# A change to a kernel

A Trainium2 kernel in raw Bass. Each change is traced through the code before it is run; then its result is given, and at the end why.

## The inputs

From the reference program:

~~~python
kernel_name = 'mk_adaln_attn_ffn_d1_seqx_r4_ed4c62'
~~~

The reference program's inputs, by name, type and shape:

~~~text
x: float32 [128, 64, 1024]
itok_B_0_15: int32 [128]
L0_cond_weights: float32 [16, 64, 64]
L0_attn_Wqkv: float32 [1024, 768]
L0_attn_bqkv: float32 [768]
L0_attn_Wo: float32 [256, 1024]
L0_attn_bo: float32 [1024]
L0_cond2_weight: float32 [16, 1024, 1024]
L0_ffn_W: float32 [1024, 1024]
L0_ffn_b: float32 [1024]
L0_ffn_A: float32 [64, 1024]
L0_ffn_B: float32 [1024, 64]
L0_ffn_gate_w: float32 [4, 1024]
L0_ffn_gate_b: float32 [4]
~~~

## The kernel

This version passes the check below. Parts that the changes do not touch are left out, as marked.

~~~python
from contextlib import ExitStack
import concourse.bass as bass
from concourse import mybir
F32, F16, I32 = mybir.dt.float32, mybir.dt.float16, mybir.dt.int32
ALU = mybir.AluOpType
ACT = mybir.ActivationFunctionType
AX = mybir.AxisListType
P = 128
S = 64
T = 1024
K = T // P
DH = 256
NC = 16
R = 64
RANKS = (8, 16, 32, 64)
G4 = len(RANKS)
RG = R + G4
BT = K * S
PT2 = 2 * BT
GR = 2 * PT2
RING = 4
PART = 2
STAGE = 2
UNIT = PART * T
TS = 4
PIECES = ((0, T), (T, T + T // 2), (T + T // 2, 2 * T))
NPC = len(PIECES)
SX = 16.0
SZ = 4.0
SC = 16.0
SW = 256.0
SP = 256.0
SU = 32.0
SO = SZ * SU
SQ = SZ * SC
EXP_SCALE = 1.0 / (SQ * SQ * DH ** 0.5)
MASKED = -1.0e30
B_QK, B_V, B_O, B_F, NBIAS = 0, 4, 6, 14, 22
def wait(eng, sem, i, a, b):
    if isinstance(i, int):
        if a * i + b > 0:
            eng.wait_ge(sem, a * i + b)
    else:
        assert a + b > 0, "the first looped step would wait for nothing: peel it"
        eng.wait_ge(sem, a * i + b)
def build(nc, NB, x_in, ids_in, wc_in, wqkv_in, wo_in, w2_in, w_in, ag_in, bl_in, bias_in, gb_in, out, x1, ws):
    NP = NB // 2
    GA = NP // 2
    IA = GA // 2
    NSL, GB, IB = NP, GA, IA
    assert GA % RING == 0 and NB <= P
    HALF, NLOAD = NB // 2, NC + 1
    UNITS_A, UNITS = NC * TS, NC * TS + K // PART
    assert UNITS_A == NP
    FA = 8 * GA
    ctx = ExitStack()
    with ctx:
        def sb(name, shape, dt):
            return ctx.enter_context(nc.sbuf_tensor(name, shape, dt))
        def sem(name):
            return ctx.enter_context(nc.semaphore(name))
        xr = sb("xr", [P, RING * GR], F32)
        stage = sb("stage", [P, STAGE, PART * T], F32)
        w2 = sb("w2", [P, 2, 2 * K * T], F16)
# ... lines 65 to 70 left out
        NQ = 3 * DH
# ... lines 72 to 81 left out
        zh_flat = sb("zh", [P, 2 * NQ], F16)
        zl_flat = sb("zl", [P, 2 * NQ], F16)
        zh = zh_flat[:, :].rearrange("p (r n) -> p r n", r=2)
        zl = zl_flat[:, :].rearrange("p (r n) -> p r n", r=2)
        qkh = sb("qkh", [P, 4, P], F16)
        qkl = sb("qkl", [P, 4, P], F16)
        wcf = sb("wcf", [P, 4, 2 * P], F32)
        wch = sb("wch", [P, 2, 2 * P], F16)
        wcl = sb("wcl", [P, 2, 2 * P], F16)
# ... lines 91 to 122 left out
        bias = sb("bias", [P, NBIAS], F32)
        biasq = sb("biasq", [P, 6], F32)
# ... lines 125 to 129 left out
        def carve(rows_, n):
            taken[0] += n
            assert taken[0] <= 2 * K * P
            return scratch[0:rows_, taken[0] - n:taken[0]]
        idc_i = sb("idc_i", [P, 1], I32)
        idr_i = sb("idr_i", [P, NB], I32)
# ... lines 136 to 150 left out
        iota_e = sb("iota_e", [P, NC], F32)
        place = sb("place", [P, 1], F32)
        per_c = sb("per_c", [NC, 14], F32)
        E_, CNT, ONE, UPTO, USED = (per_c[:, n:n + 1] for n in range(5))
        START = [per_c[:, 5 + n:6 + n] for n in range(2)]
        VALID = [per_c[:, 7 + n:8 + n] for n in range(2)]
        KEY = [per_c[:, 9 + n:10 + n] for n in range(2)]
        AT = [per_c[:, 11 + n:12 + n] for n in range(2)]
        late = sb("late", [1, 2], F32)
        order = sb("order", [1, NB + NSL + 3 * NLOAD + 2], I32)
        SRC, NEED, COND, STREAM, AFTER = 0, NB, NB + NSL, NB + NSL + NLOAD, NB + NSL + 2 * NLOAD
        BEGIN = AFTER + NLOAD
        S_OWN, S_SLOT, S_COUNT, S_UPTO, S_KEYS, S_ROWKEYS, S_SEGMENTS = 3, 10, 11, 12, 23, 24, 40
        bank = [ctx.enter_context(nc.psum_tensor(f"bank{n}", [P, 512], F32)) for n in range(8)]
        zps = [[bank[0], bank[1]], [bank[2], bank[3]]]
        qkps, chps, wops = bank[4], bank[5], [bank[6], bank[7]]
        c2ps, fps, gps, trps = bank[0:4], [bank[4], bank[5]], bank[6], bank[7]
        mtps = trps[:, 0:P].bitcast(F16)
        s_ids, s_bias, s_gb = sem("ids_loaded"), sem("biases_loaded"), sem("gate_bias_loaded")
        s_x_first = sem("x_of_pair_0_loaded")
        s_unit = [sem(f"weight_unit_{n}_loaded") for n in ("even", "odd")]
        s_wuh, s_wul = sem("unit_piece_hi"), sem("unit_piece_lo")
        s_us = [sem(f"weight_unit_{n}_stored") for n in ("even", "odd")]
        s_pt = [sem(f"condition_part{t}_loaded") for t in range(TS)]
        s_wh, s_wl = sem("weight_hi_made"), sem("weight_lo_made")
        s_cst, s_pm0, s_zero = sem("constants_made"), sem("pool_memsets"), sem("zeros_made")
        s_bq = sem("scaled_biases")
        s_sort, s_sp = sem("sort_step"), sem("sort_products")
        s_order = sem("order_ready")
        s_x, s_slots = [sem("x_even_loaded"), sem("x_odd_loaded")], sem("first_slots_loaded")
        s_st = [sem("x1_even_stored"), sem("x1_odd_stored")]
        s_last = sem("x1_last_stored")
        s_out = [sem("out_even_stored"), sem("out_odd_stored")]
        s_wc = [sem(f"mix{n}_loaded") for n in range(4)]
        s_xh, s_xl = sem("x_hi"), sem("x_lo")
        s_z, s_zh, s_zl = sem("z_done"), sem("z_hi"), sem("z_lo")
        s_wch, s_wcl = sem("mix_hi"), sem("mix_lo")
        s_qk, s_qkh, s_qkl = sem("qk_done"), sem("qk_hi"), sem("qk_lo")
        s_s, s_sm, s_e = sem("scores_done"), sem("scores_masked"), sem("exp_done")
        s_r, s_p = sem("sum_inverted"), sem("probs_ready")
# ... lines 191 to 193 left out
        s_fs = sem("ffn_cross_added")
        s_f, s_ft, s_res = sem("out_chunk_done"), sem("residual_biased"), sem("out_chunk_residual")
        s_turn_sp, s_turn_dve, s_turn_pool = sem("sp_turns"), sem("dve_turns"), sem("pool_turns")
        s_c2, s_tt, s_yf = sem("y_set_done"), sem("y_hilo_copied"), sem("y_summed")
# ... lines 198 to 201 left out
        early = w2[:, 0, :].bitcast(F32)
        chunks = []
        for k in range(K):
            chunks.append((wqkv_in[:, k * NQ:(k + 1) * NQ], early[:, k * NQ:(k + 1) * NQ], wq_h[:, k, :], wq_l[:, k, :]))
        for k in range(2):
            for n in range(0, T, T // 2):
                c = slice(n, n + T // 2)
                at = k * T + n
                chunks.append((wo_in[:, at:at + T // 2], early[:, K * NQ + at:K * NQ + at + T // 2],
                               wo_h[:, k, c], wo_l[:, k, c]))
        chunks.append((ag_in.rearrange("p (k n) -> p k n", k=K), late_f[:, 0:K * RG].rearrange("p (k n) -> p k n", k=K),
                       ag[:, :, 0:RG], ag[:, :, RG:2 * RG]))
        chunks.append((bl_in, late_f[:, T:2 * T], bl_h[:, :], bl_l[:, :]))
        NCH = len(chunks)
        s_chunk = [sem(f"chunk{n}_loaded") for n in range(NCH)]
        def unit_halves(q, final):
            if final is not None:
                return [wf[:, h * K * T + final * UNIT:h * K * T + (final + 1) * UNIT] for h in range(2)]
            return [split_w[:, q % 2, h, :] for h in range(2)]
        def group_cols(g, lo=0, n=GR):
            return xr[:, bass.ds((g % RING) * GR + lo, n)]
        def batch_view(i, q, b):
            v = group_cols(2 * i + q // 2, (q % 2) * PT2 + b * BT, BT)
            return v.rearrange("p (k s) -> p k s", k=K)
        def split_view(q, b, half):
            return xs[:, q % 2, :, half * P + b * S:half * P + (b + 1) * S]
        def chunk_view(g, m):
            return group_cols(g).rearrange("p (b k s) -> p b k s", b=4, k=K)[:, :, m, :]
        def group_before(i, u):
            if u == 1:
                return i, 0
            return None if isinstance(i, int) and i == 0 else (i - 1, 1)
        def out_share(q, n, last):
            if last and q >= 2:
                return [] if q == 2 else [2 * n, 2 * n + 1]
            return [4 * (q % 2) + n]
        def x_ready(eng, i, q, phase_b):
            u = (q // 2) % 2
            n = q // 4
            if phase_b and isinstance(i, int) and i == 0 and q < 2:
                eng.wait_ge(s_slots, 64)
            elif phase_b:
                wait(eng, s_x[u], i, 64, 16 * IA + 64 * (n + u))
            elif isinstance(i, int) and i == 0 and q == 0:
                eng.wait_ge(s_x_first, 16)
            else:
                wait(eng, s_x[u], i, 16, 16 * (n + 1))
        block = ctx.enter_context(nc.Block())
        @block.sync
        def _(sp):
            def load_x(i, u):
                sp.dma_start(group_cols(2 * i + u), x_in[bass.ds(2 * i + u, 1), :, :].rearrange("a p n -> (a p) n")
                             ).then_inc(s_x[u], 16)
            def load_mix(i, q):
                n = q % 4
                wait(sp, s_wcl, i, 4, q - 3)
                sp.sem_inc(s_turn_sp, 1)
                for b in range(2):
                    e = sp.value_load(idr_i[0:1, bass.ds(8 * i + 2 * q + b, 1)], min_val=0, max_val=NC - 1)
                    dst = wcf[b * S:(b + 1) * S, n, :].rearrange("p (t d) -> p t d", t=2)[:, :, b * S:(b + 1) * S]
                    src = wc_in[bass.ds(e, 1), :, :, :].rearrange("a c t d -> (a c) t d")
                    sp.dma_start(dst, src).then_inc(s_wc[n], 16)
            def load_chunk(n):
                src, dst, _, _ = chunks[n]
                sp.dma_start(dst, src).then_inc(s_chunk[n], 16)
            def store_x1(i, u):
                wait(sp, s_res, i, 16, 8 * (u + 1))
                sp.sem_inc(s_turn_sp, 1)
                sp.dma_start(x1[bass.ds(4 * (2 * i + u), 4), :, :].rearrange("b p n -> p b n"),
                             group_cols(2 * i + u).rearrange("p (b n) -> p b n", b=4)).then_inc(s_st[u], 16)
            def load_unit(i, q):
                if isinstance(i, int) and 4 * i + q >= UNITS_A:
                    n = 4 * i + q - UNITS_A
                    src = w_in[:, n * UNIT:(n + 1) * UNIT]
                else:
                    src = w2_in[bass.ds(i, 1), :, q * UNIT:(q + 1) * UNIT].rearrange("a p n -> (a p) n")
                sp.dma_start(stage[:, q % 2, :], src).then_inc(s_unit[q % 2], 16)
            def store_unit(i, q):
                dst = ws[bass.ds(i, 1), :, q, :, :].rearrange("a p h n -> (a p) h n")
                sp.dma_start(dst, split_w[:, q % 2, :, :]).then_inc(s_us[q % 2], 16)
            def unit_turn(i, q, load=True):
                wait(sp, s_wul, i, 4 * NPC, NPC * (q - 1))
                sp.sem_inc(s_turn_sp, 1)
                if q < 2:
                    store_unit(i - 1, q + 2)
                else:
                    store_unit(i, q - 2)
                if load:
                    load_unit(i, q)
            def batches(i, u):
                return [sp.value_load(order[0:1, bass.ds(SRC + 4 * (2 * i + u) + b, 1)], min_val=0, max_val=NB - 1)
                        for b in range(4)]
            sp.dma_start(idr_i[:, :], ids_in.to_broadcast([P, NB])).then_inc(s_ids, 16)
            sp.dma_start(idc_i[0:NB, :], ids_in.rearrange("a b -> b a")).then_inc(s_ids, 16)
            sp.dma_start(group_cols(0, 0, PT2), x_in[0, :, 0:PT2]).then_inc(s_x_first, 16)
            for n in range(2):
                load_chunk(n)
            sp.dma_start(bias[:, :], bias_in).then_inc(s_bias, 16)
            for n in range(2, 5):
                load_chunk(n)
            sp.dma_start(group_cols(0, PT2, PT2), x_in[0, :, PT2:GR]).then_inc(s_x[0], 16)
            sp.wait_ge(s_ids, 32)
            sp.wait_ge(s_zero, 1)
            load_chunk(5)
            load_mix(0, 0)
            for n in range(6, K):
                load_chunk(n)
            load_mix(0, 1)
            for n in range(2):
                sp.sem_inc(s_us[n], 16)
            load_unit(0, 0)
            load_x(0, 1)
            load_unit(0, 1)
            for n in range(K, NCH):
                load_chunk(n)
            for h in range(2):
                sp.dma_start(gb[:, h, :], gb_in.to_broadcast([P, G4])).then_inc(s_gb, 16)
            def body(i, first=False, last=False):
                for u in range(2):
                    if not last:
                        wait(sp, s_st[u], i, 16, 0)
                        sp.sem_inc(s_turn_sp, 1)
                        wait(sp, s_x[u], i, 16, 16)
                        sp.sem_inc(s_turn_sp, 1)
                        load_x(i + 1, u)
# ... lines 327 to 344 left out
            sp.wait_ge(s_order, 1)
            seconds = batches(0, 1)
            sp.wait_ge(s_st[0], 16 * (IA - 1))
            body(IA - 1, last=True)
            last_g = group_cols(GA - 1).rearrange("p (b n) -> p b n", b=4)
            for h in range(2):
                sp.wait_ge(s_res, FA - 4 + 4 * h)
                n = slice(h * BT // 2, (h + 1) * BT // 2)
                sp.dma_start(x1[NB - 4:NB, :, n].rearrange("b p n -> p b n"), last_g[:, :, n]).then_inc(s_last, 16)
            def load_slots(i, u, rs):
                for b, r in enumerate(rs):
                    sp.dma_start(group_cols(2 * i + u, b * BT, BT),
                                 x1[bass.ds(r, 1), :, :].rearrange("a p n -> (a p) n")).then_inc(s_x[u], 16)
            def store_out(i, u):
                rs = batches(i, u)
                wait(sp, s_res, i, 16, FA + 8 * (u + 1))
                sp.sem_inc(s_turn_sp, 1)
                for b, r in enumerate(rs):
                    sp.dma_start(out[bass.ds(r, 1), :, :].rearrange("a p n -> (a p) n"),
                                 group_cols(2 * i + u, b * BT, BT)).then_inc(s_out[u], 16)
            sp.wait_ge(s_st[1], 16 * (IA - 1))
            sp.wait_ge(s_st[0], 16 * IA)
# ... lines 367 to 371 left out
            def body_b(i, first=False, last=False):
                for u in range(2):
                    if not last:
                        rs = batches(i + 1, u)
                        wait(sp, s_out[u], i, 64, 0)
                        sp.sem_inc(s_turn_sp, 1)
                        wait(sp, s_x[u], i, 64, 16 * IA + 64 * u)
                        sp.sem_inc(s_turn_sp, 1)
                        load_slots(i + 1, u, rs)
                    if u == 1:
                        store_out(i, 0)
                    elif not first:
                        store_out(i - 1, 1)
            body_b(0, first=True)
            with sp.Fori(1, IB - 1) as i:
                body_b(i)
            body_b(IB - 1, last=True)
            store_out(IB - 1, 1)
            for u in range(2):
                sp.wait_ge(s_out[u], 64 * IB)
        @block.gpsimd
        def _(pool):
            pool.memset(ident[:, :], 0.0).then_inc(s_pm0, 1)
            pool.memset(ones[:, :], 1.0).then_inc(s_pm0, 1)
            pool.memset(ONE, 1.0).then_inc(s_pm0, 1)
            pool.iota(cols[:, 0:1], pattern=[[0, 1]], base=0, channel_multiplier=1,
                      allow_small_or_imprecise_dtypes=True).then_inc(s_cst, 1)
            pool.iota(iota_e[:, :], pattern=[[1, NC]], base=0, channel_multiplier=0,
                      allow_small_or_imprecise_dtypes=True).then_inc(s_cst, 1)
            pool.iota(iota_s[:, :], pattern=[[1, NB]], base=0, channel_multiplier=0,
                      allow_small_or_imprecise_dtypes=True).then_inc(s_cst, 1)
            pool.iota(E_, pattern=[[0, 1]], base=0, channel_multiplier=1,
                      allow_small_or_imprecise_dtypes=True).then_inc(s_cst, 1)
            pool.wait_ge(s_pm0, 3)
            pool.affine_select(out=lower[:, :], in_=ones[:, 0:NB], compare_op=ALU.is_gt, fill=0.0, base=0,
# ... lines 407 to 419 left out
            def link(ins):
                done[0] += 1
                ins.then_inc(s_sort, 1)
                pool.wait_ge(s_sort, done[0])
            def find_segments():
                pool.wait_ge(s_sort, S_UPTO)
                link(pool.tensor_tensor(START[0], UPTO, CNT, ALU.subtract))
                link(pool.tensor_scalar(USED, CNT, 1.0, None, ALU.min))
# ... lines 428 to 436 left out
            def order_segments():
                pool.wait_ge(s_sort, S_ROWKEYS)
                done[0] = S_ROWKEYS
                for u in range(2):
# ... lines 441 to 449 left out
            def write_order():
                pool.wait_ge(s_sort, S_SEGMENTS + 1)
                done[0] = S_SEGMENTS + 1
                n = NB + 4 * NLOAD
# ... lines 454 to 472 left out
            PACE = 8
# ... lines 474 to 490 left out
            def first_slots():
                rs = [pool.value_load(order[0:1, SRC + b:SRC + b + 1], min_val=0, max_val=NB - 1) for b in range(4)]
                begin_even, begin_last = [pool.value_load(order[0:1, BEGIN + n:BEGIN + n + 1], min_val=1,
                                                          max_val=16 * IA + 33) for n in range(2)]
# ... lines 495 to 500 left out
                pool.sem_inc(s_turn_pool, 1)
                for b, r in enumerate(rs):
                    pool.dma_start(group_cols(0, b * BT, BT),
                                   x1[bass.ds(r, 1), :, :].rearrange("a p n -> (a p) n")).then_inc(s_slots, 16)
            pool.wait_ge(s_wl, K + 4)
            pool.wait_ge(s_order, 1)
            load_condition(0)
# ... lines 508 to 513 left out
        def _(act):
            Copy, Iden = ACT.Copy, ACT.Identity
            def x_hi(i, q, phase_b=False):
                x_ready(act, i, q, phase_b)
                for b in range(2):
                    last = nc.scalar.activation(split_view(q, b, 0), batch_view(i, q, b), Copy, scale=SX)
                last.then_inc(s_xh, 1)
            def mix_hi(i, q):
                wait(act, s_wc[q % 4], i, 32, 32 * (q // 4 + 1))
                wait(act, s_u, i, 4, q - 1)
                nc.scalar.activation(wch[:, q % 2, :], wcf[:, q % 4, :], Copy, scale=SC).then_inc(s_wch, 1)
            def chunk_hi(n):
                _, src, hi, _ = chunks[n]
                act.wait_ge(s_chunk[n], 16)
                nc.scalar.activation(hi, src, Copy, scale=SW).then_inc(s_wh, 1)
            x_hi(0, 0)
            for n in range(K):
                chunk_hi(n)
                if n == 5:
                    mix_hi(0, 0)
                if n == 6:
                    x_hi(0, 1)
            def unit_hi(i, q, pieces, final=None):
                for c in pieces:
                    if c == 0:
                        wait(act, s_unit[q % 2], i, 32, 16 * (q // 2) + 16)
                        if final is None:
                            wait(act, s_us[q % 2], i, 32, 16 * (q // 2))
                    lo, hi = PIECES[c]
                    nc.scalar.activation(unit_halves(q, final)[0][:, lo:hi], stage[:, q % 2, lo:hi], Copy,
                                         scale=SW).then_inc(s_wuh, 1)
            def out_chunks(i, u, ms, phase_b=False):
                n0 = FA if phase_b else 0
                b0 = B_F if phase_b else B_O
                for m in ms:
                    x_ready(act, i, 2 * u + 1, phase_b)
                    split = (NP if phase_b else 0) + 2 * u + 2
                    wait(act, s_xl, i, 4, split)
                    ring = chunk_view(2 * i + u, m)
                    nc.scalar.activation(ring, ring, Iden, bias=bias[:, b0 + m:b0 + m + 1]).then_inc(s_ft, 1)
            def z_hi(i, q):
                wait(act, s_z, i, 4, q + 1)
                for h in range(2):
                    e = nc.scalar.activation(zh[:, q % 2, h * 384:(h + 1) * 384], zps[q % 2][h][:, 0:384], Copy,
                                             scale=SZ / (SX * SW))
                e.then_inc(s_zh, 1)
            def a_step(i, q, last=False):
                u, j = q // 2, q % 2
                before = group_before(i, u)
                def oo(n):
                    if before:
                        out_chunks(*before, out_share(q, n, last))
                    elif n % 2 == 1:
                        chunk_hi(K + 2 * q + n // 2)
                end = last and q == 3
                if end:
                    oo(0)
                else:
                    unit_hi(i, q, (0, 1))
                wait(act, s_qk, i, 4, q + 1)
                for c in range(4):
                    e = nc.scalar.activation(qkh[:, c, :], qkps[:, c * P:(c + 1) * P], Iden, bias=biasq[:, c:c + 1])
                e.then_inc(s_qkh, 1)
                if not end:
                    mix_hi(i, q + 1)
                unit_hi(i, q, (0,) if end else (2,))
                oo(1 if end else 0)
                wait(act, s_sm, i, 4, q + 1)
                nc.scalar.activation(ex[:, :], sm[:, :], ACT.Exp, bias=soft[:, 0:1], scale=-1.0,
                                     accum_out=soft[:, 1:2]).then_inc(s_e, 1)
                if not (last and q >= 2):
                    x_hi(i, q + 2)
                oo(2 if end else 1)
                wait(act, s_t, i, 4, q + 1)
                nc.scalar.copy(pth[:, :], chps[:, 0:P]).then_inc(s_pth, 1)
                if end:
                    unit_hi(i, q, (1,))
                oo(3 if end else 2)
                wait(act, s_u, i, 4, q + 1)
                nc.scalar.activation(uh[:, :], chps[:, 0:P], Copy, scale=SU / (SC * SP)).then_inc(s_uh, 1)
                if end:
                    unit_hi(i, q, (2,))
                else:
                    z_hi(i, q + 1)
                    oo(3)
                wait(act, s_o, i, 4, q + 1)
                for c in range(2):
                    e = nc.scalar.activation(oh[:, u, c, j * P:(j + 1) * P], chps[:, c * P:(c + 1) * P], Iden,
                                             bias=biasq[:, 4 + c:5 + c])
                e.then_inc(s_oh, 1)
            def a_body(i, last=False):
                for q in range(4):
                    a_step(i, q, last)
            act.sem_inc(s_last, 1)
            act.wait_ge(s_bias, 16)
            nc.scalar.activation(biasq[:, 0:4], bias[:, B_QK:B_QK + 4], Copy, scale=SQ).then_inc(s_bq, 1)
            nc.scalar.activation(biasq[:, 4:6], bias[:, B_V:B_V + 2], Copy, scale=SO).then_inc(s_bq, 1)
            act.wait_ge(s_bq, 2)
            z_hi(0, 0)
# ... lines 613 to 617 left out
            def y_set(i, q, t):
                wait(act, s_c2, i, 16, 4 * q + t + 1 + TS)
                wait(act, s_yf, i, 16, 4 * q + t - 1)
                src = c2ps[t][:, :].rearrange("p (m h n) -> p m h n", m=2, h=2)
                nc.scalar.activation(tt[:, t % 2, :, :], src[:, :, 1, :], Copy, scale=1.0 / SW).then_inc(s_tt, 1)
                wait(act, s_yf, i, 16, 4 * q + t + 1)
                nc.scalar.copy(yh[:, q // 2, 2 * t:2 * t + 2, (q % 2) * P:(q % 2 + 1) * P], yf[:, t % 2, :, :]
                               ).then_inc(s_yh, 1)
            def gate_copy(i, q):
                wait(act, s_g, i, 4, q + 1)
                wait(act, s_gs, i, 4, q)
                nc.scalar.copy(gt[:, :], gps[:, RG:2 * RG]).then_inc(s_gt, 1)
            def gate_exp(i, u):
                wait(act, s_dd, i, 2, u + 1)
                nc.scalar.activation(ee[:, :, :], dd[:, :, :], ACT.Exp).then_inc(s_ee, 1)
            def middle_copy(i, u):
                wait(act, s_mt, i, 2, u + 1)
                nc.scalar.copy(mT[:, :], mtps).then_inc(s_mT, 1)
# ... lines 636 to 664 left out
            def b_body(i, first=False, last=False):
                for q in range(4):
                    b_step(i, q, first, last)
# ... lines 668 to 677 left out
        def _(dve):
# ... lines 679 to 684 left out
            def link(ins):
                done[0] += 1
                ins.then_inc(s_sort, 1)
                dve.wait_ge(s_sort, done[0])
            def dve_copy(n, dst, src):
                dve.wait_ge(s_sp, n)
                return v.tensor_copy(dst, src)
# ... lines 692 to 707 left out
            def unit_lo(i, q, pieces, final=None):
                for c in pieces:
                    wait(dve, s_wuh, i, 4 * NPC, NPC * q + c + 1)
                    lo, hi = PIECES[c]
                    high, low = unit_halves(q, final)
                    v.scalar_tensor_tensor(out=low[:, lo:hi], in0=stage[:, q % 2, lo:hi], scalar=SW,
                                           in1=high[:, lo:hi], op0=ALU.mult, op1=ALU.subtract).then_inc(s_wul, 1)
            def x_lo(i, q, b, phase_b=False):
                x_ready(dve, i, q, phase_b)
                wait(dve, s_xh, i, 4, (NP if phase_b else 0) + q + 1)
                e = v.scalar_tensor_tensor(out=split_view(q, b, 1), in0=batch_view(i, q, b), scalar=SX,
                                           in1=split_view(q, b, 0), op0=ALU.mult, op1=ALU.subtract)
                if b == 1:
                    e.then_inc(s_xl, 1)
            def mix_lo(i, q):
                wait(dve, s_wch, i, 4, q + 1)
                v.scalar_tensor_tensor(out=wcl[:, q % 2, :], in0=wcf[:, q % 4, :], scalar=SC, in1=wch[:, q % 2, :],
                                       op0=ALU.mult, op1=ALU.subtract).then_inc(s_wcl, 1)
            def chunk_lo(n):
                _, src, hi, lo = chunks[n]
                dve.wait_ge(s_wh, n + 1)
                v.scalar_tensor_tensor(out=lo, in0=src, scalar=SW, in1=hi, op0=ALU.mult,
                                       op1=ALU.subtract).then_inc(s_wl, 1)
            link(dve_copy(1, CNT, trps[0:NC, 0:1]))
            for b in range(2):
                x_lo(0, 0, b)
            for n in range(K):
                chunk_lo(n)
                if n == 0:
                    link(dve_copy(2, UPTO, trps[0:NC, 0:1]))
                if n == 5:
                    mix_lo(0, 0)
                if n == 6:
                    for b in range(2):
                        x_lo(0, 1, b)
            def residual(i, u, ms, phase_b=False):
                n0 = FA if phase_b else 0
                for m in ms:
                    wait(dve, s_ft, i, 16, n0 + 8 * u + m + 1)
                    wait(dve, s_f, i, 16, n0 + 8 * u + m + 1)
                    ring = chunk_view(2 * i + u, m)
                    if phase_b:
                        cross = fps[m % 2][:, 2 * P:4 * P].rearrange("p (b s) -> p b s", b=4)
                        v.scalar_tensor_tensor(out=ring, in0=cross, scalar=1.0 / (SX * SW), in1=ring,
                                               op0=ALU.mult, op1=ALU.add).then_inc(s_fs, 1)
                        wait(dve, s_fs, i, 16, 8 * u + m + 1)
                    src, scale = (fps, 1.0 / (SX * SW)) if phase_b else (wops, 1.0 / (SO * SW))
                    v.scalar_tensor_tensor(out=ring, in0=src[m % 2][:, 0:2 * P].rearrange("p (b s) -> p b s", b=4),
                                           scalar=scale, in1=ring, op0=ALU.mult, op1=ALU.add).then_inc(s_res, 1)
            def z_lo(i, q):
                wait(dve, s_zh, i, 4, q + 1)
                for h in range(2):
                    c = slice(h * 384, (h + 1) * 384)
                    e = v.scalar_tensor_tensor(out=zl[:, q % 2, c], in0=zps[q % 2][h][:, 0:384],
                                               scalar=SZ / (SX * SW), in1=zh[:, q % 2, c], op0=ALU.mult,
                                               op1=ALU.subtract)
                e.then_inc(s_zl, 1)
            def a_step(i, q, last=False):
                u, j = q // 2, q % 2
                before = group_before(i, u)
                def oo(n):
                    if before:
                        residual(*before, out_share(q, n, last))
                    elif n % 2 == 1:
                        chunk_lo(K + 2 * q + n // 2)
                end = last and q == 3
                if end:
                    oo(0)
                else:
                    unit_lo(i, q, (0, 1))
                wait(dve, s_qkh, i, 4, q + 1)
                for c in range(4):
                    e = v.scalar_tensor_tensor(out=qkl[:, c, :], in0=qkps[:, c * P:(c + 1) * P],
                                               scalar=biasq[:, c:c + 1], in1=qkh[:, c, :], op0=ALU.add,
                                               op1=ALU.subtract)
                e.then_inc(s_qkl, 1)
                if end:
                    unit_lo(i, q, (0,))
                else:
                    mix_lo(i, q + 1)
                oo(1 if end else 0)
                wait(dve, s_s, i, 4, q + 1)
                dve.sem_inc(s_turn_dve, 1)
                v.tensor_tensor_reduce(out=sm[:, :], in0=chps[:, 0:P], in1=mask[:, :], scale=-EXP_SCALE,
                                       scalar=3.0e38, op0=ALU.add, op1=ALU.min,
                                       accum_out=soft[:, 0:1]).then_inc(s_sm, 1)
                wait(dve, s_e, i, 4, q + 1)
                v.reciprocal(soft[:, 2:3], soft[:, 1:2]).then_inc(s_r, 1)
                wait(dve, s_r, i, 4, q + 1)
                v.tensor_scalar(pn[:, :], ex[:, :], soft[:, 2:3], SP, ALU.mult, ALU.mult).then_inc(s_p, 1)
                if not end:
                    unit_lo(i, q, (2,))
                if not (last and q >= 2):
                    x_lo(i, q + 2, 0)
                oo(2 if end else 1)
                wait(dve, s_pth, i, 4, q + 1)
                v.tensor_tensor(ptl[:, :], chps[:, 0:P], pth[:, :], ALU.subtract).then_inc(s_ptl, 1)
                if not (last and q >= 2):
                    x_lo(i, q + 2, 1)
                if end:
                    unit_lo(i, q, (1,))
                oo(3 if end else 2)
                wait(dve, s_uh, i, 4, q + 1)
                v.scalar_tensor_tensor(out=ul[:, :], in0=chps[:, 0:P], scalar=SU / (SC * SP), in1=uh[:, :],
                                       op0=ALU.mult, op1=ALU.subtract).then_inc(s_ul, 1)
                if end:
                    unit_lo(i, q, (2,))
                else:
                    z_lo(i, q + 1)
                    oo(3)
                wait(dve, s_oh, i, 4, q + 1)
                for c in range(2):
                    e = v.scalar_tensor_tensor(out=ol[:, u, c, j * P:(j + 1) * P], in0=chps[:, c * P:(c + 1) * P],
                                               scalar=biasq[:, 4 + c:5 + c], in1=oh[:, u, c, j * P:(j + 1) * P],
                                               op0=ALU.add, op1=ALU.subtract)
                e.then_inc(s_ol, 1)
            def a_body(i, last=False):
                for q in range(4):
                    a_step(i, q, last)
            z_lo(0, 0)
            dve_copy(3, row_keys[:, :], trps[0:NC, 0:2 * NC]).then_inc(s_sort, 1)
            a_step(0, 0)
            dve_copy(4, rows[:, :], trps[0:1, 0:NB + 4 * NLOAD + NSL]).then_inc(s_sort, 1)
            for q in range(1, 4):
                a_step(0, q)
# ... lines 833 to 837 left out
            def y_set(i, q, t):
                wait(dve, s_yl, i, 16, 4 * q + t - 1)
                wait(dve, s_tt, i, 16, 4 * q + t + 1)
                src = c2ps[t][:, :].rearrange("p (m h n) -> p m h n", m=2, h=2)
                v.scalar_tensor_tensor(out=yf[:, t % 2, :, :], in0=src[:, :, 0, :], scalar=1.0 / SW, in1=tt[:, t % 2, :, :],
                                       op0=ALU.mult, op1=ALU.add).then_inc(s_yf, 1)
                wait(dve, s_yh, i, 16, 4 * q + t + 1)
                c = slice((q % 2) * P, (q % 2 + 1) * P)
                v.tensor_tensor(yl[:, q // 2, 2 * t:2 * t + 2, c], yf[:, t % 2, :, :], yh[:, q // 2, 2 * t:2 * t + 2, c],
                                ALU.subtract).then_inc(s_yl, 1)
            def gate_sum(i, q):
                wait(dve, s_gt, i, 4, q + 1)
                v.tensor_tensor(gs[:, q % 2, :], gps[:, 0:RG], gt[:, :], ALU.add).then_inc(s_gs, 1)
            STEPS = 12
            def gating(i, u, part):
                n = [0 if part == 1 else 5]
                def link(ins):
                    n[0] += 1
                    ins.then_inc(s_chain, 1)
                    wait(dve, s_chain, i, 2 * STEPS, u * STEPS + n[0])
# ... lines 858 to 920 left out
            def b_body(i, first=False, last=False):
                for q in range(4):
                    b_step(i, q, first, last)
# ... lines 924 to 934 left out
        def _(pe):
            mm = nc.tensor.matmul
            def three(dst, pairs):
                n = len(pairs)
                for k, (ah, al, bh, bl) in enumerate(pairs):
                    mm(dst, ah, bh, start=(k == 0), stop=False)
                    mm(dst, ah, bl, start=False, stop=False)
                    e = mm(dst, al, bh, start=False, stop=(k == n - 1))
                return e
            def sort_counts():
                pe.wait_ge(s_cst, 9)
                pe.wait_ge(s_sort, S_OWN)
                mm(trps[0:NC, 0:1], own[0:NB, :], ones[0:NB, 0:1], start=True, stop=True).then_inc(s_sp, 1)
            def sort_upto():
                pe.wait_ge(s_sort, S_COUNT)
                mm(trps[0:NC, 0:1], tri[:, NC:2 * NC], CNT, start=True, stop=True).then_inc(s_sp, 1)
            def sort_keys():
                pe.wait_ge(s_sort, S_KEYS)
                mm(trps[0:NC, 0:2 * NC], ones[0:NC, 0:NC], diag[:, :], start=True, stop=True).then_inc(s_sp, 1)
            def sort_rows():
                pe.wait_ge(s_sort, S_SEGMENTS)
                mm(trps[0:1, 0:NB], cols[0:NB, 0:1], hot[0:NB, :], start=True, stop=True)
                for r, by in enumerate(((E_, E_), (None, ONE), START, (ONE, ONE))):
                    dst = trps[0:1, NB + r * NLOAD:NB + (r + 1) * NLOAD]
                    for u in range(2):
                        if by[u] is not None:
                            mm(dst, by[u], load_hot[u], start=(u == 0 or by[0] is None), stop=(u == 1))
                dst = trps[0:1, NB + 4 * NLOAD:NB + 4 * NLOAD + NSL]
                for u in range(2):
                    last = mm(dst, ONE, begun[u], start=(u == 0), stop=(u == 1))
                last.then_inc(s_sp, 1)
            def z_part(i, q, ks, start_up=False):
                if ks[0] == 0:
                    wait(pe, s_xl, i, 4, q + 1)
                    wait(pe, s_zl, i, 4, q - 1)
                for k in ks:
                    if start_up:
                        pe.wait_ge(s_wl, k + 1)
                    a, b = xs[:, q % 2, k, 0:P], xs[:, q % 2, k, P:2 * P]
                    for lhs, rhs in ((a, wq_h), (a, wq_l), (b, wq_h)):
                        for h in range(2):
                            e = mm(zps[q % 2][h][:, 0:384], lhs, rhs[:, k, h * 384:(h + 1) * 384],
                                   start=(k == 0 and lhs is a and rhs is wq_h),
                                   stop=(k == K - 1 and lhs is b))
                if ks[-1] == K - 1:
                    e.then_inc(s_z, 1)
            def out_products(i, u, ms):
                wait(pe, s_ol, i, 4, 2 * u + 2)
                for m in ms:
                    wait(pe, s_res, i, 16, 8 * u + m - 1)
                    c = slice(m * P, (m + 1) * P)
                    three(wops[m % 2][:, 0:2 * P],
                          [(wo_h[:, d, c], wo_l[:, d, c], oh[:, u, d, :], ol[:, u, d, :]) for d in range(2)]
                          ).then_inc(s_f, 1)
            def a_step(i, q, last=False):
                u, j = q // 2, q % 2
                more = not (last and q == 3)
                zz = (lambda *ks: z_part(i, q + 1, ks)) if more else (lambda *ks: None)
                r = q % 2
                before = group_before(i, u)
                def oo(n):
                    if before:
                        out_products(*before, out_share(q, n, last))
                zz(0, 1)
                if not more:
                    oo(0)
                wait(pe, s_zl, i, 4, q + 1)
                wait(pe, s_wcl, i, 4, q + 1)
                for c in range(4):
                    d = slice(c * P, (c + 1) * P)
                    e = three(qkps[:, d], [(zh[:, r, d], zl[:, r, d], wch[:, r, 0:P], wcl[:, r, 0:P])])
                e.then_inc(s_qk, 1)
                if not more:
                    pe.wait_ge(s_z, NP)
                    pe.sem_inc(s_c2, TS - 1)
                zz(2, 3)
                oo(0 if more else 1)
                wait(pe, s_qkl, i, 4, q + 1)
                wait(pe, s_ol, i, 4, q)
                three(chps[:, 0:P], [(qkh[:, c, :], qkl[:, c, :], qkh[:, 2 + c, :], qkl[:, 2 + c, :])
                                     for c in range(2)]).then_inc(s_s, 1)
                zz(4, 5)
                oo(1 if more else 2)
                wait(pe, s_p, i, 4, q + 1)
                nc.tensor.transpose(chps[:, 0:P], pn[:, :], ident[:, :]).then_inc(s_t, 1)
                zz(6)
                oo(2 if more else 3)
                wait(pe, s_ptl, i, 4, q + 1)
                three(chps[:, 0:P], [(wch[:, r, P:2 * P], wcl[:, r, P:2 * P], pth[:, :], ptl[:, :])]).then_inc(s_u, 1)
                zz(7)
                if more:
                    oo(3)
                wait(pe, s_ul, i, 4, q + 1)
                for c in range(2):
                    d = slice(2 * DH + c * P, 2 * DH + (c + 1) * P)
                    e = three(chps[:, c * P:(c + 1) * P], [(zh[:, r, d], zl[:, r, d], uh[:, :], ul[:, :])])
                e.then_inc(s_o, 1)
            def a_body(i, last=False):
                for q in range(4):
                    a_step(i, q, last)
            sort_counts()
            sort_upto()
            z_part(0, 0, range(K), start_up=True)
            sort_keys()
            a_step(0, 0)
            sort_rows()
            a_step(0, 1)
            pe.wait_ge(s_wl, K + 4)
            pe.wait_ge(s_sort, S_SEGMENTS + 1)
            a_step(0, 2)
            a_step(0, 3)
            with pe.Fori(1, IA - 1) as i:
                a_body(i)
            a_body(IA - 1, last=True)
            out_products(IA - 1, 1, range(K))
            def cond_set(i, q, t, need):
                pe.wait_ge(s_pt[t], 16 * need)
                wait(pe, s_yf, i, 16, 4 * q + t - 3)
                x_pair = xs[:, q % 2, :, :]
                for m in range(2):
                    y_m = c2ps[t][:, m * 2 * P:(m + 1) * 2 * P]
                    for b in range(2):
                        hi, lo = (w2v[:, b, t, h, :].rearrange("p (k n) -> p k n", k=K) for h in range(2))
                        c = slice(m * P, (m + 1) * P)
                        at = slice(b * S, (b + 1) * S)
                        both = y_m.rearrange("p (l n) -> p l n", l=2)[:, :, at]
                        for k in range(K):
                            x_k = x_pair[:, k, :].rearrange("p (l n) -> p l n", l=2)[:, :, at]
                            mm(both, hi[:, k, c], x_k, start=(k == 0), stop=False)
                        for k in range(K):
                            e = mm(y_m[:, at], lo[:, k, c], x_pair[:, k, at], start=False, stop=(k == K - 1))
                e.then_inc(s_c2, 1)
            def gate(i, q):
                u, c = q // 2, slice((q % 2) * P, (q % 2 + 1) * P)
                wait(pe, s_yl, i, 16, 4 * q + 4)
                wait(pe, s_gs, i, 4, q)
                if isinstance(i, int) and i == 0 and q == 0:
                    pe.wait_ge(s_wl, NCH)
                for k in range(K):
                    mm(gps[:, 0:2 * RG], yh[:, u, k, c], ag[:, k, :], start=(k == 0), stop=False)
                for k in range(K):
                    e = mm(gps[:, 0:RG], yl[:, u, k, c], ag[:, k, 0:RG], start=False, stop=(k == K - 1))
                e.then_inc(s_g, 1)
            def transposes(i, u):
                wait(pe, s_m, i, 4, 2 * u + 2)
                for h in range(2):
                    e = nc.tensor.transpose(mtps[:, h * P:(h + 1) * P], mhl[:, h, :], ident16[:, :])
                e.then_inc(s_mt, 1)
            def ffn_main(i, u, m):
                if isinstance(i, int) and i == 0 and u == 0 and m == 0:
                    pe.wait_ge(s_wul, NPC * UNITS)
                wait(pe, s_res, i, 16, FA + 8 * u + m - 1)
                c = slice(m * P, (m + 1) * P)
                for k in range(K):
                    mm(fps[m % 2][:, :], wf_h[:, k, c], yhl[:, u, k, :], start=(k == 0), stop=False)
                for k in range(K):
                    mm(fps[m % 2][:, 0:2 * P], wf_l[:, k, c], yh[:, u, k, :], start=False, stop=False)
            def ffn_lora(i, u, m):
                wait(pe, s_mT, i, 2, u + 1)
                c = slice(m * P, (m + 1) * P)
                dst = fps[m % 2][:, 0:2 * P]
                mm(dst, bl_h[:, c], mT[:, :], start=False, stop=False)
                mm(dst, bl_l[:, c], mT[:, :], start=False, stop=True).then_inc(s_f, 1)
            def ffn(i, u, ms):
                for m in ms:
                    ffn_main(i, u, m)
                    ffn_lora(i, u, m)
# ... lines 1102 to 1118 left out
            def b_body(i, first=False):
                for q in range(4):
                    b_step(i, q, first)
            pe.wait_ge(s_order, 1)
            pe.wait_ge(s_res, FA)
            pe.sem_inc(s_c2, 1)
            for i in range(IB):
# ... lines 1126 to 1133 left out
def kernel(x, itok_B_0_15, L0_cond_weights, L0_attn_Wqkv, L0_attn_bqkv, L0_attn_Wo, L0_attn_bo, L0_cond2_weight,
# ... lines 1135 to 1140 left out
    NB = x.shape[0]
    def chunked(w):
        return np.ascontiguousarray(w.reshape(-1, P, w.shape[1]).transpose(1, 0, 2).reshape(P, -1))
    wc = a["L0_cond_weights"]
    bias = np.concatenate([a[n].reshape(-1, P).T for n in ("L0_attn_bqkv", "L0_attn_bo", "L0_ffn_b")], axis=1)
# ... lines 1146 to 1161 left out
    args = {n: nc.dram_tensor(n, v.shape, mybir.dt.from_np(v.dtype), kind="ExternalInput").ap()
            for n, v in arrays.items()}
    out = nc.dram_tensor("out", [NB, P, BT], F32, kind="ExternalOutput").ap()
    x1 = nc.dram_tensor("x1", [NB, P, BT], F32, kind="Internal").ap()
    ws = nc.dram_tensor("ws", [NC, P, TS, 2, K * T // TS], mybir.dt.float16, kind="Internal").ap()
# ... lines 1167 to 1171 left out
~~~

## The check

Each version is built for the chip and then run in the instruction-level simulator with its race detector on. The run must end, and the outputs must be finite and agree with the reference within bounds. A version can fail by a data race, a semaphore race, a deadlock, NaN or inf, wrong values, a read of memory that it has not written, or a refusal by the build. The simulator fills memory that was never written with NaN and refuses most reads of bytes that still belong to an earlier tile.

## Change 1, to the kernel above

~~~diff
--- before.py
+++ after.py
@@ -25,6 +25,7 @@
 TS = 4
 PIECES = ((0, T), (T, T + T // 2), (T + T // 2, 2 * T))
 NPC = len(PIECES)
+TAIL = ((0, 4), (4, 6), (6, 8))
 SX = 16.0
 SZ = 4.0
 SC = 16.0
@@ -163,7 +164,7 @@
         S_OWN, S_SLOT, S_COUNT, S_UPTO, S_KEYS, S_ROWKEYS, S_SEGMENTS = 3, 10, 11, 12, 23, 24, 40
         bank = [ctx.enter_context(nc.psum_tensor(f"bank{n}", [P, 512], F32)) for n in range(8)]
         zps = [[bank[0], bank[1]], [bank[2], bank[3]]]
-        qkps, chps, wops = bank[4], bank[5], [bank[6], bank[7]]
+        qps, kps, chps, wops = bank[4], [bank[0], bank[2]], bank[5], [bank[6], bank[7]]
         c2ps, fps, gps, trps = bank[0:4], [bank[4], bank[5]], bank[6], bank[7]
         mtps = trps[:, 0:P].bitcast(F16)
         s_ids, s_bias, s_gb = sem("ids_loaded"), sem("biases_loaded"), sem("gate_bias_loaded")
@@ -214,6 +215,8 @@
         chunks.append((bl_in, late_f[:, T:2 * T], bl_h[:, :], bl_l[:, :]))
         NCH = len(chunks)
         s_chunk = [sem(f"chunk{n}_loaded") for n in range(NCH)]
+        def qk_block(r, c):
+            return qps[:, c * P:(c + 1) * P] if c < 2 else kps[r][:, (c - 2) * P:(c - 1) * P]
         def unit_halves(q, final):
             if final is not None:
                 return [wf[:, h * K * T + final * UNIT:h * K * T + (final + 1) * UNIT] for h in range(2)]
@@ -299,13 +302,13 @@
             sp.dma_start(bias[:, :], bias_in).then_inc(s_bias, 16)
             for n in range(2, 5):
                 load_chunk(n)
-            sp.dma_start(group_cols(0, PT2, PT2), x_in[0, :, PT2:GR]).then_inc(s_x[0], 16)
             sp.wait_ge(s_ids, 32)
             sp.wait_ge(s_zero, 1)
             load_chunk(5)
             load_mix(0, 0)
             for n in range(6, K):
                 load_chunk(n)
+            sp.dma_start(group_cols(0, PT2, PT2), x_in[0, :, PT2:GR]).then_inc(s_x[0], 16)
             load_mix(0, 1)
             for n in range(2):
                 sp.sem_inc(s_us[n], 16)
@@ -386,9 +389,14 @@
             with sp.Fori(1, IB - 1) as i:
                 body_b(i)
             body_b(IB - 1, last=True)
-            store_out(IB - 1, 1)
-            for u in range(2):
-                sp.wait_ge(s_out[u], 64 * IB)
+            rs = batches(IB - 1, 1)
+            for lo, hi in TAIL:
+                sp.wait_ge(s_res, FA + 16 * IB - K + hi)
+                for b, r in enumerate(rs):
+                    sp.dma_start(out[bass.ds(r, 1), :, lo * S:hi * S].rearrange("a p n -> (a p) n"),
+                                 group_cols(GB - 1, b * BT + lo * S, (hi - lo) * S)).then_inc(s_out[1], 16)
+            sp.wait_ge(s_out[0], 64 * IB)
+            sp.wait_ge(s_out[1], 64 * (IB - 1 + len(TAIL)))
         @block.gpsimd
         def _(pool):
             pool.memset(ident[:, :], 0.0).then_inc(s_pm0, 1)
@@ -529,10 +537,8 @@
             x_hi(0, 0)
             for n in range(K):
                 chunk_hi(n)
-                if n == 5:
-                    mix_hi(0, 0)
-                if n == 6:
-                    x_hi(0, 1)
+            mix_hi(0, 0)
+            x_hi(0, 1)
             def unit_hi(i, q, pieces, final=None):
                 for c in pieces:
                     if c == 0:
@@ -572,8 +578,9 @@
                     unit_hi(i, q, (0, 1))
                 wait(act, s_qk, i, 4, q + 1)
                 for c in range(4):
-                    e = nc.scalar.activation(qkh[:, c, :], qkps[:, c * P:(c + 1) * P], Iden, bias=biasq[:, c:c + 1])
-                e.then_inc(s_qkh, 1)
+                    e = nc.scalar.activation(qkh[:, c, :], qk_block(q % 2, c), Iden, bias=biasq[:, c:c + 1])
+                    if c % 2 == 1:
+                        e.then_inc(s_qkh, 1)
                 if not end:
                     mix_hi(i, q + 1)
                 unit_hi(i, q, (0,) if end else (2,))
@@ -735,11 +742,9 @@
                 chunk_lo(n)
                 if n == 0:
                     link(dve_copy(2, UPTO, trps[0:NC, 0:1]))
-                if n == 5:
-                    mix_lo(0, 0)
-                if n == 6:
-                    for b in range(2):
-                        x_lo(0, 1, b)
+            mix_lo(0, 0)
+            for b in range(2):
+                x_lo(0, 1, b)
             def residual(i, u, ms, phase_b=False):
                 n0 = FA if phase_b else 0
                 for m in ms:
@@ -775,9 +780,9 @@
                     oo(0)
                 else:
                     unit_lo(i, q, (0, 1))
-                wait(dve, s_qkh, i, 4, q + 1)
                 for c in range(4):
-                    e = v.scalar_tensor_tensor(out=qkl[:, c, :], in0=qkps[:, c * P:(c + 1) * P],
+                    wait(dve, s_qkh, i, 8, 2 * q + c // 2 + 1)
+                    e = v.scalar_tensor_tensor(out=qkl[:, c, :], in0=qk_block(q % 2, c),
                                                scalar=biasq[:, c:c + 1], in1=qkh[:, c, :], op0=ALU.add,
                                                op1=ALU.subtract)
                 e.then_inc(s_qkl, 1)
@@ -980,6 +985,9 @@
                     e.then_inc(s_z, 1)
             def out_products(i, u, ms):
                 wait(pe, s_ol, i, 4, 2 * u + 2)
+                if isinstance(i, int) and i == 0 and u == 0 and 0 in ms:
+                    pe.wait_ge(s_wl, K + 4)
+                    pe.wait_ge(s_sort, S_SEGMENTS + 1)
                 for m in ms:
                     wait(pe, s_res, i, 16, 8 * u + m - 1)
                     c = slice(m * P, (m + 1) * P)
@@ -1002,7 +1010,7 @@
                 wait(pe, s_wcl, i, 4, q + 1)
                 for c in range(4):
                     d = slice(c * P, (c + 1) * P)
-                    e = three(qkps[:, d], [(zh[:, r, d], zl[:, r, d], wch[:, r, 0:P], wcl[:, r, 0:P])])
+                    e = three(qk_block(r, c), [(zh[:, r, d], zl[:, r, d], wch[:, r, 0:P], wcl[:, r, 0:P])])
                 e.then_inc(s_qk, 1)
                 if not more:
                     pe.wait_ge(s_z, NP)
@@ -1039,8 +1047,6 @@
             a_step(0, 0)
             sort_rows()
             a_step(0, 1)
-            pe.wait_ge(s_wl, K + 4)
-            pe.wait_ge(s_sort, S_SEGMENTS + 1)
             a_step(0, 2)
             a_step(0, 3)
             with pe.Fori(1, IA - 1) as i:
~~~

### Trace

1. Hunks in order.
 - `TAIL = ((0, 4), (4, 6), (6, 8))`, a constant.
 - `qkps` (bank 4) becomes `qps` (bank 4) plus `kps = [bank[0], bank[2]]`.
 - `qk_block(r, c)`: blocks c=0,1 go to bank 4 columns 0:256. Blocks c=2,3 go to bank 0 or 2, columns 0:256.
 - SP start-up: the second half of group 0 (`s_x[0]`) loads after chunk 7.
 - SP end: `store_out(IB - 1, 1)` becomes three partial stores on `s_out[1]`, with a new final count.
 - ACT: `mix_hi(0, 0)` and `x_hi(0, 1)` follow all chunk conversions. `s_qkh` rises twice a step.
 - DVE: the same start-up move, and the `s_qkh` wait is scaled to 8 per trip inside the c loop.
 - PE: the `s_wl` and `s_sort` waits move from before `a_step(0, 2)` into `out_products`, and `three(qk_block(...))` replaces the old target.

2. Sizes. `UNITS_A == NP` gives NP = 16*4 = 64, so NB = 128, GA = 32, IA = IB = 16, FA = 256.

3. Does writing K into bank 0 or 2 destroy z? At step q, r = q % 2, `zps[r][0]` is bank 0 or 2 and holds z(q). PE runs `wait(pe, s_zl, i, 4, q + 1)` before the qk products. `z_lo(q)` itself waits for `s_zh` q+1, so both readers of z(q) have finished. The later uses of z in this step read `zh` and `zl` in SBUF. No PSUM copy of z(q) is needed.

4. Is another accumulation group open in that bank? `zz(0, 1)` has opened z(q+1) before the qk products, but in `zps[(q+1) % 2]`. At q=0 that is banks 2 and 3, and K goes to bank 0. At q=1 it is banks 0 and 1, and K goes to bank 2. The Trainium skill's PSUM page states that a first matmul clears the bits of the whole bank over the written quadrants and leaves the data. z(q) closed at k = 7 (`stop=(k == K - 1 and lhs is b)`), so only closed groups lose bits. Block c=3 clears the bits of c=2 after that block is complete, as c=1 does to c=0 in bank 4. Each `three` finishes before the next starts.

5. Can z(q+2) overwrite K(q) while it is read? z(q+2) begins in `a_step(q+1)` at `zz(0, 1)`. `z_part` checks `s_zl` at q+1, which by itself does not cover the K readers. PE has however already passed `wait(pe, s_qkl, i, 4, q + 1)` in step q, before the scores. `s_qkl` is raised by DVE's c=3, which waits for the second `s_qkh`, so ACT's reads are included. The same line covers the loop edge: the q=3 K block in bank 2 precedes z at q=1 of the next trip. For the last step, `cond_set` writes banks 0 to 3 on PE after that same wait. Closed.

6. Bank collisions during step q. While ACT and DVE read bank 0, PE runs `zz(2, 3)` in banks 2 and 3, which are different banks. ACT against DVE: the first `s_qkh` comes with c=1, when ACT has finished bank 4. DVE then reads bank 4 (c=0,1) while ACT reads the kps bank. DVE c=2 waits for the second increment, when ACT has finished that bank. At q=0, i=0 the waits are 1,1,2,2; at q=3 they are 7,7,8,8; at i=1, q=0 they are 9,9,10,10; the last step needs 128 = 16*8. ACT produces 2*64 = 128. The counts agree. `qkh` reuse: ACT step q+1 waits `s_qk`, which PE raises after its scores of step q.

7. ACT's increment on c=1 covers c=0 as well. The skill gives ScalarE a strict FIFO queue, and DVE's increment on c=3 covers its own earlier blocks the same way, VectorE being strict FIFO too.

8. Start-up move. SP's path to the moved x load holds `s_ids`, `s_zero` and `load_mix(0, 0)`, whose `s_wcl` threshold is -3 and so waits for nothing. `load_mix(0, 1)` is likewise free (-2). No SP wait ahead of the moved DMA needs it. `x_hi(0, 1)` waits `s_x[0]` at 16, which this DMA alone supplies; the next load on `s_x[0]` comes after a wait for 16. ACT order is chunks 0..7, mix, x; DVE order is the same, with `s_wh` thresholds 1..8. `mix_hi(0, 0)` waits `s_wc[0]` at 32 and `s_u` at -1. PE's `z_part(0, 0)` needs only `s_xl` 1 and `s_wl` up to 8; its step 0 needs `s_xl` 2 and `s_wcl` 1, both made without PE progress beyond `sort_upto`. `dve_copy(2)` needs that product, which PE issues before `z_part`. No cycle.

9. Moved PE waits. `s_wl >= K + 4` covers the four `wo` chunks; `S_SEGMENTS + 1` covers DVE's reading of the rows in `trps`, bank 7. PE's next users of `wo_h`/`wo_l` and banks 6 and 7 are `out_products`. The first call is in `a_step(0, 2)`: `group_before(0, 1)` = (0, 0), `out_share(2, 0)` = [0], so `0 in ms` holds and the waits stand before the first product, m=0 in bank 6. m=1 in bank 7 comes later on the same queue. What runs between the old place and the new one? z(0,3) parts in banks 2 and 3, qk(0,2) in banks 4 and 0, using `wq`, whose eight chunks were waited for at start-up. Nothing touches bank 7 or `wo`. The producers: DVE chunks K..K+3 come in its steps 0 and 1, and `dve_copy(4)` before its step 1. Neither needs PE's step 2. Closed.

10. Tail stores. Total `s_res` is 256 + 16*16 = 512. Thresholds are 512 - 8 + hi = 508, 510, 512. `residual` for the last group waits `s_ft` and `s_f` at 8u+m+1, so m rises in order and 508 means m=0..3 are done. Source columns are b*512 + lo*64 for (hi-lo)*64; `chunk_view` places chunk m at b*512 + m*64. Destination `lo * S:hi * S` of [NB, P, 512] matches: [128, 256] or [128, 128] on both sides. `GB - 1` = 31, ring slot 3, equals 2*15+1.

11. Does DVE write bytes a tail DMA reads? DVE writes chunks 4..7 while 0..3 leave; columns are disjoint. ACT's in-place bias on m precedes its residual through `s_ft`. Closed.

12. `s_out[1]`: body stores cover i=0..14, 15*64 = 960. The tail adds 3*4*16 = 192, total 1152 = 64*(15+3). `s_out[0]` stays at 1024. Every increment is needed for the final wait. The dropped `sem_inc(s_turn_sp, 1)` has no printed waiter.

13. Partly left-out regions (`b_step`, `write_order`, `first_slots`, scratch placement) cannot be tested; no printed line uses `qkps` after the diff.

14. The riskiest access is K in banks 0 and 2, shared with z. It is closed by `wait(pe, s_zl, i, 4, q + 1)` before the write and `wait(pe, s_qkl, i, 4, q + 1)` before reuse. No fault was found, so the forecast is a pass.

Verdict before the run: it passes the check (chance of passing: 92 in 100).

### Result

The version passed the check.

## Why change 1 passed

A near version failed with a data race:

~~~text
PsumBankConflict: PSUM bank conflict (core 0): DVE READ(bank4) and the earlier Activation READ(bank4) both use PSUM bank 4, partitions 0-31, and nothing orders them: the earlier instruction is Activation instruction #23 and engine DVE is only synchronized with Activation instructions through #20.
Prior Instruction I-3565 : ACT Activation out=[dt.float16@qkh_set+384:[[512, 128], [1, 128]]] in=[dt.float32@bank4_set+384:[[512, 128], [1, 128]], dt.float32@biasq_set+3:[[6, 128], [1, 1]], 1, 0] func=ActivationFunctionType.Identity  update:S[qk_hi]++1
[cut]
~~~

From that version to this one:

~~~diff
--- before.py
+++ after.py
@@ -165,5 +165,5 @@
         bank = [ctx.enter_context(nc.psum_tensor(f"bank{n}", [P, 512], F32)) for n in range(8)]
         zps = [[bank[0], bank[1]], [bank[2], bank[3]]]
-        qkps, chps, wops = bank[4], bank[5], [bank[6], bank[7]]
+        qps, kps, chps, wops = bank[4], [bank[0], bank[2]], bank[5], [bank[6], bank[7]]
         c2ps, fps, gps, trps = bank[0:4], [bank[4], bank[5]], bank[6], bank[7]
         mtps = trps[:, 0:P].bitcast(F16)
@@ -216,4 +216,6 @@
         NCH = len(chunks)
         s_chunk = [sem(f"chunk{n}_loaded") for n in range(NCH)]
+        def qk_block(r, c):
+            return qps[:, c * P:(c + 1) * P] if c < 2 else kps[r][:, (c - 2) * P:(c - 1) * P]
         def unit_halves(q, final):
             if final is not None:
@@ -577,6 +579,7 @@
                 wait(act, s_qk, i, 4, q + 1)
                 for c in range(4):
-                    nc.scalar.activation(qkh[:, c, :], qkps[:, c * P:(c + 1) * P], Iden, bias=biasq[:, c:c + 1]
-                                         ).then_inc(s_qkh, 1)
+                    e = nc.scalar.activation(qkh[:, c, :], qk_block(q % 2, c), Iden, bias=biasq[:, c:c + 1])
+                    if c % 2 == 1:
+                        e.then_inc(s_qkh, 1)
                 if not end:
                     mix_hi(i, q + 1)
@@ -779,6 +782,6 @@
                     unit_lo(i, q, (0, 1))
                 for c in range(4):
-                    wait(dve, s_qkh, i, 16, 4 * q + c + 1)
-                    e = v.scalar_tensor_tensor(out=qkl[:, c, :], in0=qkps[:, c * P:(c + 1) * P],
+                    wait(dve, s_qkh, i, 8, 2 * q + c // 2 + 1)
+                    e = v.scalar_tensor_tensor(out=qkl[:, c, :], in0=qk_block(q % 2, c),
                                                scalar=biasq[:, c:c + 1], in1=qkh[:, c, :], op0=ALU.add,
                                                op1=ALU.subtract)
@@ -1008,5 +1011,5 @@
                 for c in range(4):
                     d = slice(c * P, (c + 1) * P)
-                    e = three(qkps[:, d], [(zh[:, r, d], zl[:, r, d], wch[:, r, 0:P], wcl[:, r, 0:P])])
+                    e = three(qk_block(r, c), [(zh[:, r, d], zl[:, r, d], wch[:, r, 0:P], wcl[:, r, 0:P])])
                 e.then_inc(s_qk, 1)
                 if not more:
~~~

The easiest break is DVE and ACT reading one bank together while they convert q and k in a pipeline. The near version raised `s_qkh` after every ACT block and let DVE start at `4 * q + c + 1`. All four blocks lay in `qkps`, bank 4, so DVE could read c=0 while ACT still read c=1 to c=3.

The message shows this. The prior instruction is ACT reading `bank4_set+384` into `qkh_set+384`, which is c=3, Activation #23. DVE is ordered only through #20, three earlier, which fits c=0. Both are reads.

The rule is in the message and on the Trainium skill's PSUM page: two engines on one bank and quadrant collide, reads against reads included.

Here `qk_block` keeps c=0,1 in bank 4 and puts c=2,3 in `kps[r]`, bank 0 or 2. ACT increments only at `if c % 2 == 1`, and DVE waits for `2 * q + c // 2 + 1`. So DVE enters a bank only after ACT has left it: 1,1,2,2 in the first step, 127,127,128,128 in the last.

The borrowed bank is safe because PE passes `wait(pe, s_zl, i, 4, q + 1)` before writing k, and `wait(pe, s_qkl, i, 4, q + 1)` before it later issues z into that bank.

The trace in hindsight. The forecast was right. Step 6 decided it: it pairs each `s_qkh` increment with the bank ACT has just finished, which is the fault in the near version's run. Steps 3 and 5 close the sharing with z.



Recounted: 2 increments in each of 64 steps give 128; tail thresholds 508, 510, 512; `s_out[1]` ends at 960 + 192 = 1152.

Step 13 names the left-out parts (`b_step`, `write_order`, `first_slots`, scratch placement) as untested. Step 8's start-up order and step 12's remark on `s_turn_sp` also border on left-out lines. The pass settles these for the simulator's check only; the chip was not run.

To carry over. When a change lets a second engine begin on PSUM blocks before the first engine has read them all, check that each semaphore step marks the end of a whole bank (for the shared quadrants), not of a column block, even if both engines only read. If blocks move to a borrowed bank, find the waits before its write and before its reuse.
